# A change to a kernel

A Trainium2 kernel in Tile for eight cores. Each change is traced through the code before it is run; then its result is given, and at the end why.

## The reference

~~~python
import numpy as np
import jax
import jax.numpy as jnp
def _softmax(x, axis=-1):
    return jax.nn.softmax(x, axis=axis)
def _gelu(x):
    return jax.nn.gelu(x, approximate=True)
def _silu(x):
    return jax.nn.silu(x)
def _sigmoid(x):
    return jax.nn.sigmoid(x)
def _layernorm(x, axis=-1, eps=1e-05):
    m = jnp.mean(x, axis=axis, keepdims=True)
    v = jnp.var(x, axis=axis, keepdims=True)
    return (x - m) / jnp.sqrt(v + eps)
def _scatter_add(tgt, idx, src, axis=0):
    return tgt.at[idx].add(src)
def _segment_sum(src, seg, n):
    return jax.ops.segment_sum(src, seg, n)
kernel_name = 'mk_cond_seq_d1_seqx_r4_d685b3'
def setup_float32(seed: int=0):
    np.random.seed(seed)
    _w = jnp.asarray
    def _rec_inputs():
        import jax
        import jax.numpy as jnp
        _rk = jax.random.key(0)
        x = -0.0003482 + 1 * jax.random.normal(jax.random.fold_in(_rk, 1), (8, 256, 288), jnp.float32)
        _lenS = 256 - jax.random.randint(jax.random.fold_in(_rk, 7), (8,), 0, max(1, 256 // 4) + 1, jnp.int32)
        _lenS2 = 256 - jax.random.randint(jax.random.fold_in(_rk, 8), (8,), 0, max(1, 256 // 4) + 1, jnp.int32)
        cond_1152 = 0.00257642 + 1.0011 * jax.random.normal(jax.random.fold_in(_rk, 11), (8, 288), jnp.float32)
        return (x, cond_1152)
    x, cond_1152 = _rec_inputs()
    def _L0_cond_setup():
        import jax, jax.numpy as jnp
        import numpy as np
        H = 288
        NH = 16
        HD = H // NH
        MLP = int(H * 4.0)
        EPS = 1e-06
        def _ln(z, scale=None):
            m = jnp.mean(z, axis=-1, keepdims=True)
            v = jnp.mean(jnp.square(z - m), axis=-1, keepdims=True)
            y = (z - m) * jax.lax.rsqrt(v + EPS)
            if scale is not None:
                y = y * scale
            return y
        key = jax.random.key(0)
        ks = jax.random.split(key, 16)
        B, N = (16, 256)
        x = jax.random.normal(ks[0], (B, N, H), dtype=jnp.float32)
        c = jax.random.normal(ks[1], (B, H), dtype=jnp.float32)
        def xav(k, fan_in, fan_out):
            lim = np.sqrt(6.0 / (fan_in + fan_out))
            return jax.random.uniform(k, (fan_in, fan_out), jnp.float32, -lim, lim)
        w_mod = 0.02 * jax.random.normal(ks[2], (H, 6 * H), dtype=jnp.float32)
        b_mod = 0.02 * jax.random.normal(ks[3], (6 * H,), dtype=jnp.float32)
        w_qkv = xav(ks[4], H, 3 * H)
        b_qkv = jnp.zeros((3 * H,), jnp.float32)
        g_q = jnp.ones((HD,), jnp.float32)
        g_k = jnp.ones((HD,), jnp.float32)
        w_proj = xav(ks[5], H, H)
        b_proj = jnp.zeros((H,), jnp.float32)
        w1 = xav(ks[6], H, MLP)
        b1 = jnp.zeros((MLP,), jnp.float32)
        w2 = xav(ks[7], MLP, H)
        b2 = jnp.zeros((H,), jnp.float32)
        return dict(x=x, c=c, w_mod=w_mod, b_mod=b_mod, w_qkv=w_qkv, b_qkv=b_qkv, g_q=g_q, g_k=g_k, w_proj=w_proj, b_proj=b_proj, w1=w1, b1=b1, w2=w2, b2=b2)
    _L0_cond_all = _L0_cond_setup()
    _L0_cond_in = {k: v for k, v in _L0_cond_all.items() if k in ('w_mod', 'b_mod', 'w_qkv', 'b_qkv', 'g_q', 'g_k', 'w_proj', 'b_proj', 'w1', 'b1', 'w2', 'b2')}
    del _L0_cond_all
    return {'x': x, 'cond_1152': cond_1152, 'L0_cond_w_mod': _L0_cond_in['w_mod'], 'L0_cond_b_mod': _L0_cond_in['b_mod'], 'L0_cond_w_qkv': _L0_cond_in['w_qkv'], 'L0_cond_b_qkv': _L0_cond_in['b_qkv'], 'L0_cond_g_q': _L0_cond_in['g_q'], 'L0_cond_g_k': _L0_cond_in['g_k'], 'L0_cond_w_proj': _L0_cond_in['w_proj'], 'L0_cond_b_proj': _L0_cond_in['b_proj'], 'L0_cond_w1': _L0_cond_in['w1'], 'L0_cond_b1': _L0_cond_in['b1'], 'L0_cond_w2': _L0_cond_in['w2'], 'L0_cond_b2': _L0_cond_in['b2']}
def reference_float32(x, cond_1152, L0_cond_w_mod, L0_cond_b_mod, L0_cond_w_qkv, L0_cond_b_qkv, L0_cond_g_q, L0_cond_g_k, L0_cond_w_proj, L0_cond_b_proj, L0_cond_w1, L0_cond_b1, L0_cond_w2, L0_cond_b2):
    import jax
    import jax.numpy as jnp
    def _L0_cond_ref(x, c, w_mod, b_mod, w_qkv, b_qkv, g_q, g_k, w_proj, b_proj, w1, b1, w2, b2):
        import jax, jax.numpy as jnp
        import numpy as np
        H = 288
        NH = 16
        HD = H // NH
        MLP = int(H * 4.0)
        EPS = 1e-06
        def _ln(z, scale=None):
            m = jnp.mean(z, axis=-1, keepdims=True)
            v = jnp.mean(jnp.square(z - m), axis=-1, keepdims=True)
            y = (z - m) * jax.lax.rsqrt(v + EPS)
            if scale is not None:
                y = y * scale
            return y
        B, N, _ = x.shape
        mod = jax.nn.swish(c) @ w_mod + b_mod
        sh_msa, sc_msa, g_msa, sh_mlp, sc_mlp, g_mlp = jnp.split(mod, 6, axis=1)
        xn = _ln(x) * (1 + sc_msa[:, None, :]) + sh_msa[:, None, :]
        qkv = xn @ w_qkv + b_qkv
        qkv = qkv.reshape(B, N, 3, NH, HD).transpose(2, 0, 3, 1, 4)
        q, k, v = (qkv[0], qkv[1], qkv[2])
        q = _ln(q, g_q)
        k = _ln(k, g_k)
        attn = jax.nn.softmax(jnp.einsum('bhqd,bhkd->bhqk', q, k) * HD ** (-0.5), axis=-1)
        o = jnp.einsum('bhqk,bhkd->bhqd', attn, v)
        o = o.transpose(0, 2, 1, 3).reshape(B, N, H) @ w_proj + b_proj
        x = x + g_msa[:, None, :] * o
        xn2 = _ln(x) * (1 + sc_mlp[:, None, :]) + sh_mlp[:, None, :]
        h = jax.nn.gelu(xn2 @ w1 + b1, approximate=True)
        x = x + g_mlp[:, None, :] * (h @ w2 + b2)
        return x
    x = _L0_cond_ref(x, cond_1152, L0_cond_w_mod, L0_cond_b_mod, L0_cond_w_qkv, L0_cond_b_qkv, L0_cond_g_q, L0_cond_g_k, L0_cond_w_proj, L0_cond_b_proj, L0_cond_w1, L0_cond_b1, L0_cond_w2, L0_cond_b2)
    return x
_drawn_inputs = setup_float32
def setup_float32(seed=0):
    import zlib
    import numpy as np
    out = dict(_drawn_inputs(seed))
    spreads = {'L0_cond_b_qkv': (0.0, 0.392),
     'L0_cond_g_q': (1.0, 0.6),
     'L0_cond_g_k': (1.0, 0.6),
     'L0_cond_b_proj': (0.0, 0.399),
     'L0_cond_b1': (0.0, 0.519),
     'L0_cond_b2': (0.0, 0.429)}
    factors = {'L0_cond_b_mod': 5.117}
    for name, (base, spread) in spreads.items():
        noise = np.random.default_rng([zlib.crc32(name.encode()), seed]).standard_normal(out[name].shape)
        drawn = base * np.exp(spread * noise) if base else spread * noise
        out[name] = jnp.asarray(drawn.astype(out[name].dtype))
    for name, factor in factors.items():
        out[name] = (out[name] * factor).astype(out[name].dtype)
    return out
def setup_inputs():
    return {k: jnp.asarray(v).astype(jnp.bfloat16) for k, v in setup_float32(0).items()}
def reference(**inputs):
    out = reference_float32(**{k: v.astype(jnp.float32) for k, v in inputs.items()})
    return jax.tree.map(lambda v: v.astype(jnp.bfloat16), out)
~~~

## The kernel

This version passes the check below.

~~~python
import math
from concourse import bass, mybir
from concourse.libnrt import PhysicalAddress, get_fabric, logical_to_physical_core_id
F32 = mybir.dt.float32
BF16 = mybir.dt.bfloat16
I32 = mybir.dt.int32
ALU = mybir.AluOpType
ACTF = mybir.ActivationFunctionType
AX = mybir.AxisListType
ET = mybir.EngineType
N_CORES = 8
H = 288
NH = 16
HD = 18
MLP = 1152
KC = 96
NM = MLP // 128
EPS = 1e-6
SAFE_BOUND = 64.0
WA = 2 * H + 32
def input_shard_spec():
    cores = ("core_a", "core_b", "hbm")
    return {"x": (cores, None, None), "cond_1152": (cores, None)}
def bc(ap, dim, n):
    ap = ap.unsqueeze(dim)
    shape = list(ap.shape)
    shape[dim] = n
    return ap.broadcast_to(shape)
def row(ap):
    return ap.rearrange("(o n) -> o n", o=1)
def kp(k):
    return KC + 1 if k == 2 else KC
def kernel(tc, ins, outs):
    nc = tc.nc
    with (
        tc.sbuf_pool(name="sb", bufs=1) as sb,
        tc.sbuf_pool(name="prob", bufs=3) as prob,
        tc.psum_pool(name="ps", bufs=1) as ps,
    ):
        body(tc, nc, ins, outs[0], sb, prob, ps)
def body(tc, nc, ins, out, sb, prob, ps):
    x = ins["x"]
    c = ins["cond_1152"]
    w_mod, b_mod = ins["L0_cond_w_mod"], ins["L0_cond_b_mod"]
    w_qkv, b_qkv = ins["L0_cond_w_qkv"], ins["L0_cond_b_qkv"]
    g_q, g_k = ins["L0_cond_g_q"], ins["L0_cond_g_k"]
    w_proj, b_proj = ins["L0_cond_w_proj"], ins["L0_cond_b_proj"]
    w1, b1 = ins["L0_cond_w1"], ins["L0_cond_b1"]
    w2, b2 = ins["L0_cond_w2"], ins["L0_cond_b2"]
    pe, dve, act, pool = nc.tensor, nc.vector, nc.scalar, nc.gpsimd
    def S(shape, dt, name):
        return sb.tile(shape, dt, name=name)
    def P(bank, name, shape, dt=F32):
        return ps.tile(list(shape), dt, name=name, offset=2048 * bank)
    tok = [slice(0, 128), slice(128, 256)]
    xs = S([128, 2, H], BF16, "xs")
    cT = S([KC, 3], BF16, "cT")
    gqk = S([1, 2, HD], BF16, "gqk")
    wm = S([KC + 1, 3, 6 * H], BF16, "wm")
    wq = S([KC + 1, 3, 3 * H], BF16, "wq")
    wp = S([73, 4, H], BF16, "wp")
    w1s = S([KC + 1, 3, MLP], BF16, "w1s")
    w2s = S([128, NM, H], BF16, "w2s")
    b2b = S([128, H], BF16, "b2b")
    w_mod_v = w_mod.rearrange("(k p) n -> p k n", p=KC)
    w_qkv_v = w_qkv.rearrange("(k p) n -> p k n", p=KC)
    nc.sync.dma_start(out=xs[:], in_=x.rearrange("o (t p) h -> p (o t) h", p=128))
    nc.sync.dma_start(out=wq[0:KC, :, 0 : 2 * H], in_=w_qkv_v[:, :, 0 : 2 * H])
    nc.sync.dma_start(out=wm[KC : KC + 1, 2, :], in_=row(b_mod))
    nc.sync.dma_start(out=wq[KC : KC + 1, 2, :], in_=row(b_qkv))
    nc.sync.dma_start(out=gqk[:, 0, :], in_=row(g_q))
    nc.sync.dma_start(out=gqk[:, 1, :], in_=row(g_k))
    nc.sync.dma_start(out=wq[0:KC, :, 2 * H :], in_=w_qkv_v[:, :, 2 * H :])
    nc.sync.dma_start(out=wm[0:KC, :, WA:], in_=w_mod_v[:, :, WA:])
    wp_v = w_proj.rearrange("(a b c m) n -> b m a c n", a=2, b=2, c=2)
    for i in range(2):
        for j in range(2):
            nc.sync.dma_start(out=wp[36 * i : 36 * i + 36, 2 * j : 2 * j + 2, :], in_=wp_v[i, :, j])
    nc.sync.dma_start(out=w1s[0:KC], in_=w1.rearrange("(k p) n -> p k n", p=KC))
    nc.sync.dma_start(out=w2s[:], in_=w2.rearrange("(m p) n -> p m n", p=128))
    nc.sync.dma_start(out=wp[72:73, 3, :], in_=row(b_proj))
    nc.sync.dma_start(out=w1s[KC : KC + 1, 2, :], in_=row(b1))
    nc.sync.dma_start(out=b2b[:], in_=row(b2).broadcast_to([128, H]))
    eps = S([128, 1], F32, "eps")
    ident = S([128, 128], BF16, "ident")
    nhalf = S([128, NH], F32, "nhalf")
    mean128 = S([128, 128], BF16, "mean128")
    one1 = S([1, 1], F32, "one1")
    ebase = S([KC, 3], F32, "ebase")
    qk = S([128, 2, 2, 2, 8, 32], BF16, "qk")
    va = S([128, 2, NH, HD + 1], BF16, "va")
    xnT = [S([KC + 1, 3, 128], BF16, f"xnT{t}") for t in range(2)]
    xmT = [S([KC + 1, 3, 128], BF16, f"xmT{t}") for t in range(2)]
    oT = [S([128, 4, 128], BF16, f"oT{t}") for t in range(2)]
    sT = S([KC + 1, 3], BF16, "sT")
    sB = S([KC + 1, 3, 128], BF16, "sB")
    grow = S([1, 4, 32], F32, "grow")
    every = S([128, 2, N_CORES, H], BF16, "every")
    tiny = S([128, 1], F32, "tiny")
    with tc.manual_schedule(engines={ET.PE, ET.DVE, ET.Activation, ET.Pool}):
        with nc.allow_non_contiguous_dma(reason="288 elements"):
            act.dma_start(out=cT[:], in_=c.rearrange("o (k p) -> p (o k)", p=KC))
        act.dma_start(out=wm[0:KC, :, 0:WA], in_=w_mod_v[:, :, 0:WA])
        dve.memset(mean128[:], 1.0 / 128.0)
        dve.memset(eps[:], EPS)
        dve.memset(one1[:], 1.0)
        act.activation(out=tiny[:], in_=eps[:], func=ACTF.Sqrt)
        dve.memset(wq[KC : KC + 1, 0:2, 0 : 2 * H], 0.0)
        dve.memset(grow[:], 0.0)
        dve.memset(grow[:, :, 0:1], 1.0)
        pool.memset(ident[:], 1.0)
        pool.affine_select(
            out=ident[:], in_=ident[:], pattern=[[-1, 128]], compare_op=ALU.is_equal,
            fill=0.0, base=0, channel_multiplier=1,
        )
        pool.memset(ebase[:], math.e)
        pool.memset(sT[:], 1.0)
        pool.memset(nhalf[:], -0.5)
        for t in range(2):
            pool.memset(xnT[t][KC : KC + 1, 2, :], 1.0)
        dve.memset(qk[:].rearrange("p a b c d e -> p (a b c d e)"), 0.0)
        def keep_busy(n, dst, cols=512):
            for _ in range(n):
                pe.matmul(
                    dst[:, 0:cols], lhsT=mean128[:], rhs=bc(mean128[:], 1, 4)[:, 0 : cols // 128, :],
                    start=True, stop=True, skip_group_check=True,
                )
        busy = P(5, "busy", [128, 512])
        keep_busy(9, busy)
        st = S([128, 2, 6], F32, "st")
        mv = S([128, 2, 2], F32, "mv")
        sd = S([128, 2], F32, "sd")
        rs = S([128, 2], F32, "rs")
        nmr = S([128, 2], F32, "nmr")
        xc = [S([128, H], BF16, f"xc{t}") for t in range(2)]
        for t in range(2):
            dve.bn_stats(out=st[:, t, :], in_=xs[:, t, :])
        for t in range(2):
            dve.bn_aggr(out=mv[:, t, :], in_=st[:, t, :])
        act.activation(out=sd[:], in_=mv[:, :, 1], func=ACTF.Sqrt, bias=eps[:])
        dve.reciprocal(rs[:], sd[:])
        dve.scalar_tensor_tensor(out=nmr[:], in0=mv[:, :, 0], scalar=-1.0, in1=rs[:], op0=ALU.mult, op1=ALU.mult)
        act.activation(out=xc[1][:], in_=xs[:, 1, :], func=ACTF.Identity, bias=nmr[:, 1:2], scale=rs[:, 1:2])
        dve.tensor_scalar(
            out=xc[0][:], in0=xs[:, 0, :], scalar1=mv[:, 0, 0:1], scalar2=rs[:, 0:1], op0=ALU.subtract, op1=ALU.mult
        )
        nega = S([KC, 3], F32, "nega")
        ex = S([KC, 3], F32, "ex")
        sg = S([KC, 3], F32, "sg")
        pool.tensor_scalar(out=nega[:], in0=cT[:], scalar1=-1.0, scalar2=80.0, op0=ALU.mult, op1=ALU.min)
        pool.tensor_tensor(out=ex[:], in0=ebase[:], in1=nega[:], op=ALU.pow)
        dve.tensor_scalar(out=ex[:], in0=ex[:], scalar1=1.0, scalar2=None, op0=ALU.add)
        dve.reciprocal(sg[:], ex[:])
        dve.tensor_tensor(out=sT[0:KC], in0=sg[:], in1=cT[:], op=ALU.mult)
        xT_ps = [P(2 + t, f"xT{t}", [KC, 3, 128], BF16) for t in range(2)]
        for t in range(2):
            for k in range(3):
                pe.transpose(xT_ps[t][:, k, :], xc[t][:, k * KC : (k + 1) * KC], ident[:])
        wsum = S([KC + 1, 2, 3, 2, 8], F32, "wsum")
        wneg = S([KC + 1, 2, 3, 2, 8], BF16, "wneg")
        tree = S([KC + 1, 3, 8, 12], F32, "tree")
        def by_head(half, s):
            a = s * H + half * (H // 2)
            return wq[:, :, a : a + H // 2].rearrange("p k (g d) -> p k g d", d=HD)
        def means(half, s):
            dve.tensor_reduce(out=wsum[:, half, :, s], in_=by_head(half, s), axis=AX.X, op=ALU.add)
        def means_tree(half, s):
            w = by_head(half, s)
            pool.tensor_tensor(out=tree[:, :, :, 0:9], in0=w[:, :, :, 0:9], in1=w[:, :, :, 9:18], op=ALU.add)
            pool.tensor_tensor(out=tree[:, :, :, 9:12], in0=tree[:, :, :, 0:3], in1=tree[:, :, :, 3:6], op=ALU.add)
            pool.tensor_tensor(out=tree[:, :, :, 9:12], in0=tree[:, :, :, 9:12], in1=tree[:, :, :, 6:9], op=ALU.add)
            pool.tensor_tensor(out=tree[:, :, :, 9], in0=tree[:, :, :, 9], in1=tree[:, :, :, 10], op=ALU.add)
            pool.tensor_tensor(out=wsum[:, half, :, s], in0=tree[:, :, :, 9], in1=tree[:, :, :, 11], op=ALU.add)
        def means_scale(half):
            dve.tensor_scalar(
                out=wneg[:, half].rearrange("p a b c -> p (a b c)"), in0=wsum[:, half].rearrange("p a b c -> p (a b c)"),
                scalar1=-1.0 / HD, scalar2=None, op0=ALU.mult,
            )
        means_tree(0, 0)
        means(0, 1)
        means_scale(0)
        means_tree(1, 0)
        pool.tensor_copy(sB[:], bc(sT[:], 2, 128))
        modv = S([KC, 12], F32, "modv")
        def mod_cols(dst, j0, bank):
            mp = P(bank, f"mod_ps{dst}", [128, 6])
            for j in range(6):
                a = (j0 + j) * KC
                w = min(128, 6 * H - a)
                for k in range(3):
                    pe.matmul(
                        mp[0:w, j : j + 1], lhsT=wm[0 : kp(k), k, a : a + w], rhs=sT[0 : kp(k), k : k + 1],
                        start=(k == 0), stop=(k == 2),
                    )
            return mp
        def mod_evac(mp, dst):
            dve.tensor_copy(modv[:, dst : dst + 3], mp[0:KC, 0:3])
            dve.tensor_scalar(
                out=modv[:, dst + 3 : dst + 6], in0=mp[0:KC, 3:6], scalar1=1.0, scalar2=None, op0=ALU.add
            )
        keep_busy(2, busy)
        mp = mod_cols(0, 0, 4)
        keep_busy(4, busy)
        mod_evac(mp, 0)
        def modulate(dst, src_ps, o, k, on_act):
            sc, sh = modv[:, o + 3 + k : o + 4 + k], modv[:, o + k : o + k + 1]
            if on_act:
                act.activation(out=dst[0:KC, k, :], in_=src_ps[:, k, :], func=ACTF.Identity, bias=sh, scale=sc)
            else:
                dve.tensor_scalar(
                    out=dst[0:KC, k, :], in0=src_ps[:, k, :], scalar1=sc, scalar2=sh, op0=ALU.mult, op1=ALU.add
                )
        for k in range(3):
            modulate(xnT[0], xT_ps[0], 0, k, False)
            modulate(xnT[1], xT_ps[1], 0, k, True)
        means(1, 1)
        means_scale(1)
        gg = S([1, HD], F32, "gg")
        gvec = S([128, 1], F32, "gvec")
        gmax = S([1, 1], F32, "gmax")
        unsafe = S([1, 1], I32, "unsafe")
        def gains():
            dve.scalar_tensor_tensor(
                out=gg[:], in0=gqk[:, 0, :], scalar=HD**-0.5, in1=gqk[:, 1, :], op0=ALU.mult, op1=ALU.mult
            )
            dve.tensor_reduce(out=gmax[:], in_=gg[:], axis=AX.X, op=ALU.max, apply_absolute_value=True)
            dve.tensor_scalar(
                out=unsafe[:], in0=gmax[:], scalar1=float(HD), scalar2=SAFE_BOUND, op0=ALU.mult, op1=ALU.is_gt
            )
            dve.tensor_copy(grow[:, :, 1 : HD + 1], bc(gg[:], 1, 4))
            gv_ps = P(4, "gv_ps", [128, 1])
            pe.matmul(gv_ps[:], lhsT=grow[:].rearrange("p a b -> p (a b)"), rhs=one1[:], start=True, stop=True)
            dve.tensor_copy(gvec[:], gv_ps[:])
        HH = H // 2
        sq = S([128, 2, 2, 2 * HH], F32, "sq")
        ss = S([128, 2, 2, NH], F32, "ss")
        sdk = S([128, 2, 2, NH], F32, "sdk")
        rqk = S([128, 2, 2, NH], F32, "rqk")
        def heads(ap):
            return ap.rearrange("p (h d) -> p h d", d=HD)
        def project(half, t, pq):
            for k in range(3):
                pe.matmul(
                    pq[:, 0:H].rearrange("p (s e) -> p s e", s=2), lhsT=xnT[t][0 : kp(k), k, :],
                    rhs=wq[0 : kp(k), k, 0 : 2 * H].rearrange("p (s a e) -> p s a e", s=2, a=2)[:, :, half],
                    start=(k == 0), stop=False,
                )
            for k in range(3):
                pe.matmul(
                    heads(pq[:, 0:H]), lhsT=xnT[t][0 : kp(k), k, :],
                    rhs=bc(wneg[0 : kp(k), half, k].rearrange("p s h -> p (s h)"), 2, HD), start=False, stop=(k == 2),
                )
        def sumsq(half, t):
            dve.tensor_reduce(out=ss[:, half, t], in_=heads(sq[:, half, t]), axis=AX.X, op=ALU.add)
        def normed(half, t, pq):
            dve.tensor_tensor(
                out=qk[:, half, t].rearrange("p s h d -> p (s h) d")[:, :, 1 : HD + 1],
                in0=heads(pq[:, 0:H]), in1=bc(rqk[:, half, t], 2, HD), op=ALU.mult,
            )
        kT = S([128, 4, 256], BF16, "kT")
        qT = S([128, 4, 256], BF16, "qT")
        def flip(half, t, bank, name):
            f = P(bank, name, [128, 2, 2, 128], BF16)
            for s in (1, 0):
                for g in range(2):
                    pe.transpose(
                        f[:, s, g, :], qk[:, half, t, s, 4 * g : 4 * g + 4, :].rearrange("p h d -> p (h d)"), ident[:]
                    )
            return f
        def evac_k(half, t, f):
            dve.tensor_scalar(
                out=kT[:, 2 * half : 2 * half + 2, tok[t]], in0=f[:, 1], scalar1=gvec[:], scalar2=None, op0=ALU.mult
            )
        def evac_q(half, t, f):
            dve.tensor_copy(qT[:, 2 * half : 2 * half + 2, tok[t]], f[:, 0])
        def fallback():
            nmax = S([128, 2, 2, 8], F32, "nmax")
            for half in range(2):
                for t in range(2):
                    pq = P(0, f"f_{half}{t}", [128, 512])
                    project(half, t, pq)
                    dve.tensor_copy(sq[:, half, t], pq[:, 0:H])
                    dve.tensor_tensor(out=sq[:, half, t], in0=sq[:, half, t], in1=sq[:, half, t], op=ALU.mult)
                    sumsq(half, t)
                    pool.tensor_scalar(
                        out=sdk[:, half, t], in0=ss[:, half, t], scalar1=1.0 / HD, scalar2=EPS,
                        op0=ALU.mult, op1=ALU.add,
                    )
                    pool.tensor_tensor(out=rqk[:, half, t], in0=sdk[:, half, t], in1=nhalf[:], op=ALU.pow)
                    normed(half, t, pq)
                    f = flip(half, t, 1, f"f_f{half}{t}")
                    evac_k(half, t, f)
                    evac_q(half, t, f)
                for t in range(2):
                    for h in range(8):
                        g, j = 2 * half + h // 4, h % 4
                        fp = P(6 + h % 2, f"f_s{half}{t}{h}", [128, 512])
                        pe.matmul(
                            fp[:, 0:256], lhsT=qT[32 * j : 32 * j + 32, g, tok[t]],
                            rhs=kT[32 * j : 32 * j + 32, g, :], start=True, stop=True,
                        )
                        dve.tensor_reduce(
                            out=nmax[:, half, t, h : h + 1], in_=fp[:, 0:256], axis=AX.X, op=ALU.max, negate=True
                        )
            for half in range(2):
                dve.tensor_copy(qk[:, half, :, 0, :, 0:1], nmax[:, half].unsqueeze(3))
        gains()
        flag = nc.values_load(
            unsafe[0:1, 0:1], engines=(ET.PE, ET.DVE, ET.Pool), min_val=0, max_val=1,
            skip_runtime_bounds_check_because="is_gt writes 0 or 1",
        )
        with tc.If(flag > 0, preferred_fallthrough_block=False):
            fallback()
        pool.memset(va[:, :, :, HD : HD + 1], 1.0)
        for t in range(2):
            pool.memset(oT[t][:], 1.0)
            pool.memset(xmT[t][KC : KC + 1, 2, :], 1.0)
        pq = {}
        def square(half, t):
            act.activation(out=sq[:, half, t], in_=pq[half, t][:, 0:H], func=ACTF.Square)
        def project_v(t):
            vp = P(2 + t, f"v_ps{t}", [128, H])
            for k in range(3):
                pe.matmul(
                    vp[:], lhsT=xnT[t][0 : kp(k), k, :], rhs=wq[0 : kp(k), k, 2 * H : 3 * H],
                    start=(k == 0), stop=(k == 2),
                )
            return vp
        for half in range(2):
            for t in range(2):
                pq[half, t] = P(6 * half + t, f"pq{half}{t}", [128, 512])
                project(half, t, pq[half, t])
        vp = [project_v(t) for t in range(2)]
        square(0, 0)
        sumsq(0, 0)
        square(0, 1)
        sumsq(0, 1)
        act.activation(out=sdk[:, 0], in_=ss[:, 0], func=ACTF.Sqrt, bias=eps[:], scale=1.0 / HD)
        square(1, 0)
        dve.reciprocal(rqk[:, 0], sdk[:, 0])
        act.activation(out=tiny[:], in_=eps[:], func=ACTF.Exp)
        square(1, 1)
        normed(0, 0, pq[0, 0])
        normed(0, 1, pq[0, 1])
        busy = P(5, "busy1", [128, 512])
        keep_busy(3, busy)
        fl = [flip(0, 0, 0, "fA0")]
        keep_busy(1, busy, 128)
        fl.append(flip(0, 1, 1, "fA1"))
        evac_k(0, 0, fl[0])
        evac_q(0, 0, fl[0])
        evac_k(0, 1, fl[1])
        act.activation(out=va[:, 0, :, 0:HD], in_=heads(vp[0][:]), func=ACTF.Copy)
        dve.tensor_copy(va[:, 1, :, 0:HD], heads(vp[1][:]))
        evac_q(0, 1, fl[1])
        nv = S([128, 2 * NH * 2], F32, "nv")
        ny = S([128, 2 * NH * 2], F32, "ny")
        na = S([128, 2 * NH * 2], F32, "na")
        def newton(half):
            v, y, a = nv[:, 0 : 2 * NH], ny[:, 0 : 2 * NH], na[:, 0 : 2 * NH]
            dve.tensor_scalar(
                out=v, in0=ss[:, half].rearrange("p t h -> p (t h)"), scalar1=1.0 / HD, scalar2=EPS,
                op0=ALU.mult, op1=ALU.add,
            )
            dve.tensor_scalar(
                out=a.bitcast(I32), in0=v.bitcast(I32), scalar1=1, scalar2=None, op0=ALU.arith_shift_right
            )
            dve.tensor_scalar(
                out=y.bitcast(I32), in0=a.bitcast(I32), scalar1=-1.0, scalar2=float(0x5F3759DF),
                op0=ALU.mult, op1=ALU.add,
            )
            for i in range(3):
                dve.tensor_tensor(out=a, in0=y, in1=y, op=ALU.mult)
                dve.scalar_tensor_tensor(out=a, in0=a, scalar=-0.5, in1=v, op0=ALU.mult, op1=ALU.mult)
                dst = rqk[:, half].rearrange("p t h -> p (t h)") if i == 2 else y
                dve.scalar_tensor_tensor(out=dst, in0=a, scalar=1.5, in1=y, op0=ALU.add, op1=ALU.mult)
        steps = [(t, gp, jp) for gp in range(2) for t in range(2) for jp in range(2)]
        sp, pt, op, ob_ps = {}, {}, {}, {}
        def spare(n, tile, lo, cols=192):
            for _ in range(n):
                pe.matmul(
                    tile[:, lo : lo + cols], lhsT=mean128[:], rhs=bc(mean128[:, 0:64], 1, 3)[:, 0 : cols // 64, :],
                    start=True, stop=True, skip_group_check=True,
                )
        def scores(n):
            t, gp, jp = steps[n]
            sp[n] = P(2 + 2 * (n % 2), f"s_ps{n}", [128, 2, 2, 2, 128])
            for gi in range(2):
                for kt in range(2):
                    for ji in range(2):
                        j, g = 2 * jp + ji, 2 * gp + gi
                        pe.matmul(
                            sp[n][:, ji, gi, kt, :], lhsT=kT[32 * j : 32 * j + 32, g, tok[kt]],
                            rhs=qT[32 * j : 32 * j + 32, g, tok[t]], start=True, stop=True,
                        )
        def expo(n):
            pt[n] = prob.tile([128, 2, 2, 2, 128], BF16, name="pt")
            act.activation(out=pt[n][:], in_=sp[n][:], func=ACTF.Exp)
        def attend(n):
            t, gp, jp = steps[n]
            if t not in op:
                ob_ps[t] = P(t, f"o_ps{t}", [128, 512])
                op[t] = ob_ps[t][:, 0 : NH * (HD + 1)].rearrange(
                    "p (a b c d e) -> p a b c d e", a=2, b=2, c=2, d=2
                )
            for ji in range(2):
                for gi in range(2):
                    h = 8 * gp + 4 * gi + 2 * jp + ji
                    for kt in range(2):
                        pe.matmul(
                            op[t][:, gp, gi, jp, ji, :], lhsT=pt[n][:, ji, gi, kt, :], rhs=va[:, kt, h, :],
                            start=(kt == 0), stop=(kt == 1),
                        )
        rec = [S([128, 4, 2, 2], F32, f"rec{t}") for t in range(2)]
        on = [S([128, 4, 2, 2, HD], BF16, f"on{t}") for t in range(2)]
        def normalise(n):
            t, gp, jp = steps[n]
            i = 2 * gp + jp
            dve.reciprocal(rec[t][:, i], op[t][:, gp, :, jp, :, HD])
            dve.tensor_tensor(
                out=on[t][:, i], in0=op[t][:, gp, :, jp, :, 0:HD], in1=bc(rec[t][:, i], 3, HD), op=ALU.mult
            )
        def out_T(t, lo, hi, bank):
            f = P(bank, f"oT_ps{t}{lo}", [72, hi - lo, 128], BF16)
            for i in range(lo, hi):
                pe.transpose(f[:, i - lo, :], on[t][:, i].rearrange("p a b d -> p (a b d)"), ident[:])
            dve.tensor_copy(oT[t][0:72, lo:hi], f[:])
        x1 = {}
        def residual(t):
            x1[t] = P(6 + t, f"x1_{t}", [128, 512])
            pe.matmul(x1[t][:, 0:H], lhsT=ident[:], rhs=xs[:, t, :], start=True, stop=False, skip_group_check=True)
        def proj(t, lo, hi):
            for k in range(lo, hi):
                n = 73 if k == 3 else 72
                pe.matmul(
                    x1[t][:, 0:H], lhsT=oT[t][0:n, k, :], rhs=wp[0:n, k, :],
                    start=False, stop=(k == 3), skip_group_check=True,
                )
        st2 = [S([128, 6], F32, f"st2{t}") for t in range(2)]
        mv2 = [S([128, 2], F32, f"mv2{t}") for t in range(2)]
        rs2 = [S([128, 1], F32, f"rs2{t}") for t in range(2)]
        xc2 = [S([128, H], BF16, f"xc2{t}") for t in range(2)]
        dg = [S([128, 128], BF16, f"dg{t}") for t in range(2)]
        def norm2(t):
            dve.bn_stats(out=st2[t][:], in_=x1[t][:, 0:H])
            dve.bn_aggr(out=mv2[t][:], in_=st2[t][:])
            dve.tensor_scalar(out=rs2[t][:], in0=mv2[t][:, 1:2], scalar1=EPS, scalar2=None, op0=ALU.add)
            pool.tensor_tensor(out=rs2[t][:], in0=rs2[t][:], in1=nhalf[:, 0:1], op=ALU.pow)
            dve.tensor_scalar(
                out=xc2[t][:], in0=x1[t][:, 0:H], scalar1=mv2[t][:, 0:1], scalar2=None, op0=ALU.subtract
            )
            dve.tensor_scalar(out=dg[t][:], in0=ident[:], scalar1=rs2[t][:], scalar2=None, op0=ALU.mult)
        def mlp_T(t, banks):
            f = [P(banks[i], f"xT2_{t}{i}", [KC, 2, 128]) for i in range(2)]
            for k in (0, 2, 1):
                pe.matmul(
                    f[k // 2][:, k % 2, :], lhsT=xc2[t][:, k * KC : (k + 1) * KC], rhs=dg[t][:], start=True, stop=True
                )
            for k in (0, 2, 1):
                dst, src = xmT[t][0:KC, k, :], f[k // 2][:, k % 2, :]
                sc, sh = modv[:, 9 + k : 10 + k], modv[:, 6 + k : 7 + k]
                if k == 2:
                    act.activation(out=dst, in_=src, func=ACTF.Identity, bias=sh, scale=sc)
                else:
                    dve.tensor_scalar(out=dst, in0=src, scalar1=sc, scalar2=sh, op0=ALU.mult, op1=ALU.add)
        hT = [S([128, NM, 128], BF16, f"hT{t}") for t in range(2)]
        hp = {}
        def up(t, i, bank):
            hp[t, i] = P(bank, f"h_ps{t}{i}", [128, 3, 128])
            for m in range(3):
                for k in range(3):
                    pe.matmul(
                        hp[t, i][:, m, :], lhsT=w1s[0 : kp(k), k, (3 * i + m) * 128 : (3 * i + m + 1) * 128],
                        rhs=xmT[t][0 : kp(k), k, :], start=(k == 0), stop=(k == 2),
                    )
        def gelu(t, i):
            act.activation(out=hT[t][:, 3 * i : 3 * i + 3, :], in_=hp[t, i][:], func=ACTF.Gelu_apprx_tanh)
        ob = [S([128, H], BF16, f"ob{t}") for t in range(2)]
        def down_bias(t):
            pe.matmul(x1[t][:, 0:H], lhsT=mean128[:], rhs=b2b[:], start=False, stop=False, skip_group_check=True)
        def down(t, i):
            for m in range(3 * i, 3 * i + 3):
                pe.matmul(
                    x1[t][:, 0:H], lhsT=hT[t][:, m, :], rhs=w2s[:, m, :],
                    start=False, stop=(m == NM - 1), skip_group_check=True,
                )
        gate = S([128, 2, H], BF16, "gate")
        def gates(i, j0, bank):
            gp = P(bank, f"gate_ps{i}", [128, H])
            for k in range(3):
                pe.matmul(
                    gp[:], lhsT=sB[0 : kp(k), k, :], rhs=wm[0 : kp(k), k, j0 * H : (j0 + 1) * H],
                    start=(k == 0), stop=(k == 2),
                )
            return gp
        def warm(n, t):
            spare(n, ob_ps[t], 304)
        scores(0)
        expo(0)
        scores(1)
        expo(1)
        sumsq(1, 0)
        sumsq(1, 1)
        newton(1)
        normed(1, 0, pq[1, 0])
        normed(1, 1, pq[1, 1])
        scores(2)
        expo(2)
        attend(0)
        warm(4, 0)
        scores(3)
        expo(3)
        attend(1)
        warm(4, 0)
        fl = [flip(1, t, 6 + t, f"fB{t}") for t in range(2)]
        evac_k(1, 0, fl[0])
        evac_k(1, 1, fl[1])
        evac_q(1, 0, fl[0])
        evac_q(1, 1, fl[1])
        scores(4)
        expo(4)
        attend(2)
        warm(2, 1)
        mp = mod_cols(6, 9, 6)
        mod_evac(mp, 6)
        gp0 = gates(0, 2, 7)
        dve.tensor_copy(gate[:, 0, :], gp0[:])
        normalise(0)
        normalise(1)
        scores(5)
        expo(5)
        attend(3)
        gp1 = gates(1, 5, 6)
        dve.tensor_copy(gate[:, 1, :], gp1[:])
        warm(2, 1)
        dve.tensor_tensor(out=wp[0:72, 0:3], in0=wp[0:72, 0:3], in1=bc(gate[0:72, 0, :], 1, 3), op=ALU.mult)
        dve.tensor_tensor(out=wp[0:73, 3], in0=wp[0:73, 3], in1=gate[0:73, 0, :], op=ALU.mult)
        pool.tensor_tensor(out=b2b[:], in0=b2b[:], in1=gate[:, 1, :], op=ALU.mult)
        for m in range(3, NM):
            pool.tensor_tensor(out=w2s[:, m, :], in0=w2s[:, m, :], in1=gate[:, 1, :], op=ALU.mult)
        residual(0)
        scores(6)
        expo(6)
        attend(4)
        warm(3, 1)
        normalise(4)
        out_T(0, 0, 3, 7)
        proj(0, 0, 3)
        scores(7)
        expo(7)
        attend(5)
        warm(1, 1)
        normalise(5)
        out_T(0, 3, 4, 7)
        proj(0, 3, 4)
        residual(1)
        norm2(0)
        warm(2, 1)
        normalise(2)
        normalise(3)
        dve.tensor_tensor(out=w2s[:, 0:3], in0=w2s[:, 0:3], in1=bc(gate[:, 1, :], 1, 3), op=ALU.mult)
        attend(6)
        act.activation(out=tiny[:], in_=eps[:], func=ACTF.Gelu_apprx_tanh)
        normalise(6)
        out_T(1, 0, 3, 0)
        proj(1, 0, 3)
        attend(7)
        mlp_T(0, (2, 3))
        normalise(7)
        up(0, 0, 4)
        gelu(0, 0)
        out_T(1, 3, 4, 0)
        proj(1, 3, 4)
        up(0, 1, 5)
        gelu(0, 1)
        norm2(1)
        up(0, 2, 2)
        gelu(0, 2)
        down_bias(0)
        down(0, 0)
        down(0, 1)
        mlp_T(1, (0, 3))
        up(1, 0, 4)
        down(0, 2)
        gelu(1, 0)
        up(1, 1, 5)
        dve.tensor_copy(ob[0][:], x1[0][:, 0:H])
        gelu(1, 1)
        up(1, 2, 1)
        gelu(1, 2)
        down_bias(1)
        for i in range(3):
            down(1, i)
        dve.tensor_copy(ob[1][:], x1[1][:, 0:H])
    out_v = out.rearrange("r (t p) h -> p t r h", p=128)
    with tc.collective(replica_groups=[list(range(N_CORES))], shared_outs=[every[:]], sems=2) as cc:
        for arm in tc.SwitchCoreId([ET.Pool, ET.SP]):
            rank = arm.logical % 8
            def peer(r):
                phys = logical_to_physical_core_id(arm.logical - rank + r, arm.node_id_4)
                return PhysicalAddress.from_phys(phys, node_id=arm.node_id_4)
            def mask(a, b):
                return get_fabric().get_dma_mask(a.rid, int(a.se_id), b.rid, int(b.se_id))
            if rank == 0:
                n_eng = sum(bin(mask(peer(r), arm.pa)).count("1") for r in range(1, N_CORES))
                cc.wait_entry_barrier(synchronizes=[every[:]])
                for t in range(2):
                    nc.sync.dma_start(out=out_v[:, t, 0, :], in_=ob[t][:])
                    cc.wait_inc(cc.sems[t], n_eng, acquire=[every[:, t, 1:, :]])
                    nc.sync.dma_start(out=out_v[:, t, 1:, :], in_=every[:, t, 1:, :])
            else:
                dst = peer(0)
                for t in range(2):
                    cc.remote_dma(
                        every[:, t, rank, :], ob[t][:], remote_sem=cc.sems[t],
                        pid=dst.pnc, routing_id=dst.rid, dma_engine_mask=mask(arm.pa, dst),
                    )
~~~

## The check

Each version is built for the chip and then run in the instruction-level simulator with its race detector on. The run must end, and the outputs must be finite and agree with the reference within bounds. A version can fail by a data race, a semaphore race, a deadlock, NaN or inf, wrong values, a read of memory that it has not written, or a refusal by the build. The simulator fills memory that was never written with NaN and refuses most reads of bytes that still belong to an earlier tile. Tile gives a tile its slot at its first write; tiles of one tag take their slots in the order in which the code first writes them, while other ready work may be reordered; a deadlock over slots is found when the kernel is built. The race detector takes semaphore waits and drains, with what follows from them, as order. Queue order serves between TensorE's matmuls and transposes, except in the row-tile case below; on another engine it does not order a compute instruction's write after an earlier compute instruction's read, whatever the distance. It also counts as data races, when nothing orders them, two engines on one PSUM bank and 32-partition quadrant, reads included; two matmuls from different row tiles of one tiling mode into one bank and quadrant; and two Pool instructions in which different Q7 cores both read or both write the same 16 partitions, the cores being counted from each operand's start partition. A wait on an engine's compute instruction covers its earlier compute instructions. Most reads of SBUF or PSUM bytes last written under another tensor's name are refused, padding included.

## Change 1, to the kernel above

~~~diff
--- before.py
+++ after.py
@@ -66,10 +66,7 @@
     w_qkv_v = w_qkv.rearrange("(k p) n -> p k n", p=KC)
     nc.sync.dma_start(out=xs[:], in_=x.rearrange("o (t p) h -> p (o t) h", p=128))
     nc.sync.dma_start(out=wq[0:KC, :, 0 : 2 * H], in_=w_qkv_v[:, :, 0 : 2 * H])
-    nc.sync.dma_start(out=wm[KC : KC + 1, 2, :], in_=row(b_mod))
-    nc.sync.dma_start(out=wq[KC : KC + 1, 2, :], in_=row(b_qkv))
-    nc.sync.dma_start(out=gqk[:, 0, :], in_=row(g_q))
-    nc.sync.dma_start(out=gqk[:, 1, :], in_=row(g_k))
+    nc.sync.dma_start(out=wm[0:KC, :, 0:WA], in_=w_mod_v[:, :, 0:WA])
     nc.sync.dma_start(out=wq[0:KC, :, 2 * H :], in_=w_qkv_v[:, :, 2 * H :])
     nc.sync.dma_start(out=wm[0:KC, :, WA:], in_=w_mod_v[:, :, WA:])
     wp_v = w_proj.rearrange("(a b c m) n -> b m a c n", a=2, b=2, c=2)
@@ -100,7 +97,10 @@
     with tc.manual_schedule(engines={ET.PE, ET.DVE, ET.Activation, ET.Pool}):
         with nc.allow_non_contiguous_dma(reason="288 elements"):
             act.dma_start(out=cT[:], in_=c.rearrange("o (k p) -> p (o k)", p=KC))
-        act.dma_start(out=wm[0:KC, :, 0:WA], in_=w_mod_v[:, :, 0:WA])
+        act.dma_start(out=gqk[:, 0, :], in_=row(g_q))
+        act.dma_start(out=gqk[:, 1, :], in_=row(g_k))
+        act.dma_start(out=wq[KC : KC + 1, 2, :], in_=row(b_qkv))
+        act.dma_start(out=wm[KC : KC + 1, 2, :], in_=row(b_mod))
         dve.memset(mean128[:], 1.0 / 128.0)
         dve.memset(eps[:], EPS)
         dve.memset(one1[:], 1.0)
@@ -149,9 +149,21 @@
         sg = S([KC, 3], F32, "sg")
         pool.tensor_scalar(out=nega[:], in0=cT[:], scalar1=-1.0, scalar2=80.0, op0=ALU.mult, op1=ALU.min)
         pool.tensor_tensor(out=ex[:], in0=ebase[:], in1=nega[:], op=ALU.pow)
+        gg = S([1, HD], F32, "gg")
+        gvec = S([128, 1], F32, "gvec")
+        gmax = S([1, 1], F32, "gmax")
+        unsafe = S([1, 1], I32, "unsafe")
         dve.tensor_scalar(out=ex[:], in0=ex[:], scalar1=1.0, scalar2=None, op0=ALU.add)
+        dve.scalar_tensor_tensor(
+            out=gg[:], in0=gqk[:, 0, :], scalar=HD**-0.5, in1=gqk[:, 1, :], op0=ALU.mult, op1=ALU.mult
+        )
         dve.reciprocal(sg[:], ex[:])
+        dve.tensor_reduce(out=gmax[:], in_=gg[:], axis=AX.X, op=ALU.max, apply_absolute_value=True)
         dve.tensor_tensor(out=sT[0:KC], in0=sg[:], in1=cT[:], op=ALU.mult)
+        dve.tensor_scalar(
+            out=unsafe[:], in0=gmax[:], scalar1=float(HD), scalar2=SAFE_BOUND, op0=ALU.mult, op1=ALU.is_gt
+        )
+        dve.tensor_copy(grow[:, :, 1 : HD + 1], bc(gg[:], 1, 4))
         xT_ps = [P(2 + t, f"xT{t}", [KC, 3, 128], BF16) for t in range(2)]
         for t in range(2):
             for k in range(3):
@@ -178,7 +190,6 @@
             )
         means_tree(0, 0)
         means(0, 1)
-        means_scale(0)
         means_tree(1, 0)
         pool.tensor_copy(sB[:], bc(sT[:], 2, 128))
         modv = S([KC, 12], F32, "modv")
@@ -200,7 +211,11 @@
             )
         keep_busy(2, busy)
         mp = mod_cols(0, 0, 4)
-        keep_busy(4, busy)
+        flag = nc.values_load(
+            unsafe[0:1, 0:1], engines=(ET.PE, ET.DVE, ET.Pool), min_val=0, max_val=1,
+            skip_runtime_bounds_check_because="is_gt writes 0 or 1",
+        )
+        keep_busy(3, busy)
         mod_evac(mp, 0)
         def modulate(dst, src_ps, o, k, on_act):
             sc, sh = modv[:, o + 3 + k : o + 4 + k], modv[:, o + k : o + k + 1]
@@ -213,24 +228,11 @@
         for k in range(3):
             modulate(xnT[0], xT_ps[0], 0, k, False)
             modulate(xnT[1], xT_ps[1], 0, k, True)
+        means_scale(0)
+        gv_ps = P(4, "gv_ps", [128, 1])
+        pe.matmul(gv_ps[:], lhsT=grow[:].rearrange("p a b -> p (a b)"), rhs=one1[:], start=True, stop=True)
         means(1, 1)
-        means_scale(1)
-        gg = S([1, HD], F32, "gg")
-        gvec = S([128, 1], F32, "gvec")
-        gmax = S([1, 1], F32, "gmax")
-        unsafe = S([1, 1], I32, "unsafe")
-        def gains():
-            dve.scalar_tensor_tensor(
-                out=gg[:], in0=gqk[:, 0, :], scalar=HD**-0.5, in1=gqk[:, 1, :], op0=ALU.mult, op1=ALU.mult
-            )
-            dve.tensor_reduce(out=gmax[:], in_=gg[:], axis=AX.X, op=ALU.max, apply_absolute_value=True)
-            dve.tensor_scalar(
-                out=unsafe[:], in0=gmax[:], scalar1=float(HD), scalar2=SAFE_BOUND, op0=ALU.mult, op1=ALU.is_gt
-            )
-            dve.tensor_copy(grow[:, :, 1 : HD + 1], bc(gg[:], 1, 4))
-            gv_ps = P(4, "gv_ps", [128, 1])
-            pe.matmul(gv_ps[:], lhsT=grow[:].rearrange("p a b -> p (a b)"), rhs=one1[:], start=True, stop=True)
-            dve.tensor_copy(gvec[:], gv_ps[:])
+        dve.tensor_copy(gvec[:], gv_ps[:])
         HH = H // 2
         sq = S([128, 2, 2, 2 * HH], F32, "sq")
         ss = S([128, 2, 2, NH], F32, "ss")
@@ -304,11 +306,7 @@
                         )
             for half in range(2):
                 dve.tensor_copy(qk[:, half, :, 0, :, 0:1], nmax[:, half].unsqueeze(3))
-        gains()
-        flag = nc.values_load(
-            unsafe[0:1, 0:1], engines=(ET.PE, ET.DVE, ET.Pool), min_val=0, max_val=1,
-            skip_runtime_bounds_check_because="is_gt writes 0 or 1",
-        )
+        means_scale(1)
         with tc.If(flag > 0, preferred_fallthrough_block=False):
             fallback()
         pool.memset(va[:, :, :, HD : HD + 1], 1.0)
@@ -331,50 +329,37 @@
                 pq[half, t] = P(6 * half + t, f"pq{half}{t}", [128, 512])
                 project(half, t, pq[half, t])
         vp = [project_v(t) for t in range(2)]
+        def root(half):
+            act.activation(out=sdk[:, half], in_=ss[:, half], func=ACTF.Sqrt, bias=eps[:], scale=1.0 / HD)
         square(0, 0)
         sumsq(0, 0)
         square(0, 1)
         sumsq(0, 1)
-        act.activation(out=sdk[:, 0], in_=ss[:, 0], func=ACTF.Sqrt, bias=eps[:], scale=1.0 / HD)
+        root(0)
         square(1, 0)
+        square(1, 1)
+        sumsq(1, 0)
         dve.reciprocal(rqk[:, 0], sdk[:, 0])
+        normed(0, 0, pq[0, 0])
+        sumsq(1, 1)
+        root(1)
         act.activation(out=tiny[:], in_=eps[:], func=ACTF.Exp)
-        square(1, 1)
-        normed(0, 0, pq[0, 0])
         normed(0, 1, pq[0, 1])
         busy = P(5, "busy1", [128, 512])
-        keep_busy(3, busy)
         fl = [flip(0, 0, 0, "fA0")]
-        keep_busy(1, busy, 128)
+        keep_busy(2, busy)
         fl.append(flip(0, 1, 1, "fA1"))
         evac_k(0, 0, fl[0])
         evac_q(0, 0, fl[0])
         evac_k(0, 1, fl[1])
-        act.activation(out=va[:, 0, :, 0:HD], in_=heads(vp[0][:]), func=ACTF.Copy)
-        dve.tensor_copy(va[:, 1, :, 0:HD], heads(vp[1][:]))
+        keep_busy(3, busy)
+        for t in range(2):
+            dve.tensor_copy(va[:, t, :, 0:HD], heads(vp[t][:]))
         evac_q(0, 1, fl[1])
-        nv = S([128, 2 * NH * 2], F32, "nv")
-        ny = S([128, 2 * NH * 2], F32, "ny")
-        na = S([128, 2 * NH * 2], F32, "na")
-        def newton(half):
-            v, y, a = nv[:, 0 : 2 * NH], ny[:, 0 : 2 * NH], na[:, 0 : 2 * NH]
-            dve.tensor_scalar(
-                out=v, in0=ss[:, half].rearrange("p t h -> p (t h)"), scalar1=1.0 / HD, scalar2=EPS,
-                op0=ALU.mult, op1=ALU.add,
-            )
-            dve.tensor_scalar(
-                out=a.bitcast(I32), in0=v.bitcast(I32), scalar1=1, scalar2=None, op0=ALU.arith_shift_right
-            )
-            dve.tensor_scalar(
-                out=y.bitcast(I32), in0=a.bitcast(I32), scalar1=-1.0, scalar2=float(0x5F3759DF),
-                op0=ALU.mult, op1=ALU.add,
-            )
-            for i in range(3):
-                dve.tensor_tensor(out=a, in0=y, in1=y, op=ALU.mult)
-                dve.scalar_tensor_tensor(out=a, in0=a, scalar=-0.5, in1=v, op0=ALU.mult, op1=ALU.mult)
-                dst = rqk[:, half].rearrange("p t h -> p (t h)") if i == 2 else y
-                dve.scalar_tensor_tensor(out=dst, in0=a, scalar=1.5, in1=y, op0=ALU.add, op1=ALU.mult)
-        steps = [(t, gp, jp) for gp in range(2) for t in range(2) for jp in range(2)]
+        dve.reciprocal(rqk[:, 1], sdk[:, 1])
+        for t in range(2):
+            normed(1, t, pq[1, t])
+        steps = [(0, 0, 0), (0, 0, 1), (1, 0, 0), (0, 1, 0), (0, 1, 1), (1, 0, 1), (1, 1, 0), (1, 1, 1)]
         sp, pt, op, ob_ps = {}, {}, {}, {}
         def spare(n, tile, lo, cols=192):
             for _ in range(n):
@@ -499,79 +484,69 @@
         expo(0)
         scores(1)
         expo(1)
-        sumsq(1, 0)
-        sumsq(1, 1)
-        newton(1)
-        normed(1, 0, pq[1, 0])
-        normed(1, 1, pq[1, 1])
-        scores(2)
-        expo(2)
-        attend(0)
-        warm(4, 0)
-        scores(3)
-        expo(3)
-        attend(1)
-        warm(4, 0)
         fl = [flip(1, t, 6 + t, f"fB{t}") for t in range(2)]
         evac_k(1, 0, fl[0])
         evac_k(1, 1, fl[1])
         evac_q(1, 0, fl[0])
         evac_q(1, 1, fl[1])
-        scores(4)
-        expo(4)
-        attend(2)
-        warm(2, 1)
+        scores(2)
+        expo(2)
+        attend(0)
         mp = mod_cols(6, 9, 6)
         mod_evac(mp, 6)
+        scores(3)
+        expo(3)
+        attend(1)
         gp0 = gates(0, 2, 7)
         dve.tensor_copy(gate[:, 0, :], gp0[:])
         normalise(0)
         normalise(1)
+        scores(4)
+        expo(4)
+        attend(2)
+        gp1 = gates(1, 5, 6)
+        dve.tensor_copy(gate[:, 1, :], gp1[:])
+        pool.tensor_tensor(out=b2b[:], in0=b2b[:], in1=gate[:, 1, :], op=ALU.mult)
+        for m in range(4, NM):
+            pool.tensor_tensor(out=w2s[:, m, :], in0=w2s[:, m, :], in1=gate[:, 1, :], op=ALU.mult)
+        dve.tensor_tensor(out=wp[0:72, 0:3], in0=wp[0:72, 0:3], in1=bc(gate[0:72, 0, :], 1, 3), op=ALU.mult)
+        dve.tensor_tensor(out=wp[0:73, 3], in0=wp[0:73, 3], in1=gate[0:73, 0, :], op=ALU.mult)
         scores(5)
         expo(5)
         attend(3)
-        gp1 = gates(1, 5, 6)
-        dve.tensor_copy(gate[:, 1, :], gp1[:])
-        warm(2, 1)
-        dve.tensor_tensor(out=wp[0:72, 0:3], in0=wp[0:72, 0:3], in1=bc(gate[0:72, 0, :], 1, 3), op=ALU.mult)
-        dve.tensor_tensor(out=wp[0:73, 3], in0=wp[0:73, 3], in1=gate[0:73, 0, :], op=ALU.mult)
-        pool.tensor_tensor(out=b2b[:], in0=b2b[:], in1=gate[:, 1, :], op=ALU.mult)
-        for m in range(3, NM):
-            pool.tensor_tensor(out=w2s[:, m, :], in0=w2s[:, m, :], in1=gate[:, 1, :], op=ALU.mult)
         residual(0)
+        residual(1)
+        normalise(3)
+        spare(3, x1[1], 304)
         scores(6)
         expo(6)
         attend(4)
-        warm(3, 1)
         normalise(4)
-        out_T(0, 0, 3, 7)
-        proj(0, 0, 3)
+        spare(3, x1[1], 304)
+        out_T(0, 0, 4, 0)
+        proj(0, 0, 4)
+        norm2(0)
         scores(7)
         expo(7)
+        spare(2, x1[1], 304)
         attend(5)
-        warm(1, 1)
+        normalise(2)
         normalise(5)
-        out_T(0, 3, 4, 7)
-        proj(0, 3, 4)
-        residual(1)
-        norm2(0)
-        warm(2, 1)
-        normalise(2)
-        normalise(3)
-        dve.tensor_tensor(out=w2s[:, 0:3], in0=w2s[:, 0:3], in1=bc(gate[:, 1, :], 1, 3), op=ALU.mult)
+        dve.tensor_tensor(out=w2s[:, 0:4], in0=w2s[:, 0:4], in1=bc(gate[:, 1, :], 1, 4), op=ALU.mult)
+        act.activation(out=tiny[:], in_=eps[:], func=ACTF.Gelu_apprx_tanh)
+        spare(2, x1[1], 304)
         attend(6)
-        act.activation(out=tiny[:], in_=eps[:], func=ACTF.Gelu_apprx_tanh)
+        mlp_T(0, (2, 3))
         normalise(6)
         out_T(1, 0, 3, 0)
+        attend(7)
         proj(1, 0, 3)
-        attend(7)
-        mlp_T(0, (2, 3))
         normalise(7)
         up(0, 0, 4)
         gelu(0, 0)
-        out_T(1, 3, 4, 0)
+        out_T(1, 3, 4, 1)
+        up(0, 1, 5)
         proj(1, 3, 4)
-        up(0, 1, 5)
         gelu(0, 1)
         norm2(1)
         up(0, 2, 2)
@@ -580,8 +555,8 @@
         down(0, 0)
         down(0, 1)
         mlp_T(1, (0, 3))
+        down(0, 2)
         up(1, 0, 4)
-        down(0, 2)
         gelu(1, 0)
         up(1, 1, 5)
         dve.tensor_copy(ob[0][:], x1[0][:, 0:H])
~~~

### Trace

1. The hunks, in order.
 - Sync DMA list: `wm[0:KC, :, 0:WA]` joins it; the b_mod, b_qkv, g_q and g_k rows leave.
 - Act queue: those four rows are issued there instead.
 - Gains arithmetic (`gg`, `gmax`, `unsafe`, `grow`) moves up among the DVE sigmoid steps.
 - `means_scale(0)`, `means_scale(1)`, `values_load` and `gv_ps` (bank 4) move; one `keep_busy` on bank 5 shrinks.
 - Norm block: `root(1)` with a reciprocal replaces `newton`; both `va` copies go to DVE; `steps` is reordered.
 - Attention block: the `warm` calls on `ob_ps` (banks 0, 1) go; `spare(.., x1[1], 304)` comes (bank 7); `residual(1)` moves up; `out_T(0, 0, 4, 0)` uses bank 0 and `out_T(1, 3, 4, 1)` bank 1; the w2s split is now 4 and 5.
 - Tail: `down(0, 2)` goes ahead of `up(1, 0, 4)`.

2. DMA rows. Are all bytes that are read still written? `by_head` reads 97 partitions of `wq`. Rows 0..95 come from sync; row 96 for k=0,1 comes from the DVE memset; row 96 for k=2 comes from `act.dma_start(out=wq[KC : KC + 1, 2, :]`. `mod_cols(0, 0, 4)` reads columns up to 5*96+128 = 608 = WA, inside the moved DMA, and row 96 of k=2 from the b_mod DMA. All are written under the same names before the readers in program order, so Tile sees the dependencies. Closed.

3. Gains moved up. `gg` reads `gqk`, loaded by the act DMAs. `grow` was zeroed and its column 0 set to 1 earlier by DVE, and `grow[:, :, 1 : HD + 1]` takes [1,4,18]. `unsafe` is written before `nc.values_load`. That load stops PE, DVE and Pool only until a DVE op that sits earlier on DVE's queue and needs nothing after the load. No cycle. `tc.If` still follows the load, and `means_scale(1)` precedes it, so `fallback` finds `wneg` complete.

4. Bank 4. `gv_ps` is first written after `mod_cols` filled `mod_ps0` and after `mod_evac(mp, 0)` in code order. The DVE copy into `gvec` follows before `scores(1)` takes banks 4-5. Closed.

5. Norm block. Can ACT and DVE wait on each other? ACT: square 00, 01, root 0, square 10, 11, root 1, Exp. DVE: sumsq 00, 01, 10, reciprocal 0, normed 00, sumsq 11, normed 01. root 0 needs sumsq 01; sumsq 10 needs square 10, which follows root 0; root 1 needs sumsq 11, which needs square 11. Every wait points backward. `sdk[:, 1]` is written by root 1 before `dve.reciprocal(rqk[:, 1], sdk[:, 1])`, and `newton` has no remaining caller. Banks 6, 7 are read by `normed(1, t, ..)` before `fB0`, `fB1` are written there.

6. New `steps`: n=0 (0,0,0), 1 (0,0,1), 2 (1,0,0), 3 (0,1,0), 4 (0,1,1), 5 (1,0,1), 6 (1,1,0), 7 (1,1,1). With `i = 2 * gp + jp`, t=0 gets i=0..3 from n=0,1,3,4; t=1 gets i=0,1,2,3 from n=2,5,6,7. `out_T(0, 0, 4, 0)` follows normalise 0,1,3,4. `out_T(1, 0, 3, 0)` follows normalise 2,5,6. `out_T(1, 3, 4, 1)` follows normalise 7. Scores 3 needs g=2,3, and the half-1 evacuations precede it. Closed.

7. Slots. `pt` has three: expo(3) needs attend(0), which stands before scores(3) on PE; expo(7) needs attend(4), already issued. Score banks: scores(n) reuses the pair of n-2, whose expo was issued earlier. No deadlock.

8. Banks 0 and 1. Does `oT_ps00` enter bank 0 while `o_ps0` is still wanted? The last accesses to `o_ps0` are attend(4) and normalise(4), and no `warm(.., 0)` call is left. Bank 1: `o_ps1` ends with normalise(7), ahead of `out_T(1, 3, 4, 1)`. `mlp_T(1, (0, 3))` comes after `oT_ps10` was copied out, and `up(1, 2, 1)` after `oT_ps13`. Closed.

9. Banks 6 and 7. Bank 6: fB0, mod_ps6, gate_ps1, then x1_0, each evacuated first. Bank 7: fB1, gate_ps0, then x1_1. No stale bytes are read.

10. What do the spare matmuls do to bank 7? `residual(1)` issues `pe.matmul(x1[t][:, 0:H], lhsT=ident[:], rhs=xs[:, t, :], start=True, stop=False, ...)`: columns 0..287 hold xs, and their written bits are set. Then `spare(3, x1[1], 304)` issues three matmuls into columns 304..495 with `start=True, stop=True`. The tile is [128, 512] F32 at offset 2048*7, which is exactly one 2 KiB bank, and `lhsT=mean128[:]` gives 128 output partitions, so all four quadrants are covered. The Trainium skill's page "PSUM — Partial Sum Buffer" states that a first matmul clears the written bits over the whole bank on the quadrants it writes, whichever columns it writes, and leaves the data. Columns 0..287 therefore keep xs with their bits clear.

11. Is anything between the last spare and `proj(1, 0, 3)` going to set those bits again? The spares are 3, 3, 2 and 2 in number, the last just before `attend(6)`. After that PE runs attend(6), mlp_T(0) on banks 2 and 3, out_T(1, 0, 3) on bank 0, and attend(7) on bank 1. None of these touches bank 7. Then `proj(1, 0, 3)` with k=0 writes `x1[t][:, 0:H]` with `start=False`. Where the bit is clear, the same page gives an overwrite. The residual is replaced by the k=0 product; k=1, 2, 3 then add.

12. Was the same call harmless before? The old filler was `spare(n, ob_ps[t], 304)`. In that bank every attend group runs `start=(kt == 0)` to `stop=(kt == 1)` without a filler in between, so no open sum was cut. Here the group on `x1[1]` stays open from `residual(1)` across all ten spares, and `skip_group_check=True` on both sides withholds the group check's objection.

13. Effect: `x1[1]` becomes attention projection plus bias without x for tokens 128..255. `norm2(1)` normalises the wrong row, and `ob[1]` lacks x, whose spread is about 1. All values are finite, since layer norm adds EPS. `x1[0]` in bank 6 has no filler after `residual(0)` and is right.

14. Remaining places. `gate` scaling: DVE covers w2s 0..3 and Pool 4..8, once each, before `down`. In the tail, `down(0, 2)` needs gelu(0, 2) only, and `up(1, 0, 4)` waits on gelu(0, 0). The collective is unchanged.

15. Weighing: no race, deadlock, unwritten read or refusal was found on the printed lines. The lost residual follows from PE program order alone, on every schedule. The forecast is finite wrong values in the second half of the tokens on every core.

Verdict before the run: it gives wrong values (chance of passing: 5 in 100).

### Result

The version gave wrong values.

~~~text
AssertionError: relative error 6.988418e-01 > 2e-2
assert 0.6988417627147412 < 0.02
~~~

## Trying a fix

Steps 10 to 12 of the trace found this fault. The relative error 6.988418e-01 against 2e-2 is `x1[1]` losing `xs`: ten spare matmuls with `start=True` clear bank 7's written bits after `residual(1)`, so `proj(1, 0, 3)` overwrites. A repair must open that sum after the last spare.

~~~diff
--- before.py
+++ after.py
@@ -413,5 +413,6 @@
         x1 = {}
         def residual(t):
-            x1[t] = P(6 + t, f"x1_{t}", [128, 512])
+            if t not in x1:
+                x1[t] = P(6 + t, f"x1_{t}", [128, 512])
             pe.matmul(x1[t][:, 0:H], lhsT=ident[:], rhs=xs[:, t, :], start=True, stop=False, skip_group_check=True)
         def proj(t, lo, hi):
@@ -516,5 +517,5 @@
         attend(3)
         residual(0)
-        residual(1)
+        x1[1] = P(7, "x1_1", [128, 512])
         normalise(3)
         spare(3, x1[1], 304)
@@ -536,4 +537,5 @@
         act.activation(out=tiny[:], in_=eps[:], func=ACTF.Gelu_apprx_tanh)
         spare(2, x1[1], 304)
+        residual(1)
         attend(6)
         mlp_T(0, (2, 3))
~~~

All ten spares now precede `residual(1)`, whose `start=True` writes columns 0 to 287 and sets their bits; nothing touches bank 7 again before `proj(1, 0, 3)`, so `xs` stays in the sum. The tile is still one bank at offset 2048 * 7, and its first write still waits for `gate_ps0` to be copied out. Fillers and the new schedule remain. The only risk is a second fault that the wrong values hid; none shows in the printed lines. Chance of passing: 90 in 100.

The patched version passed the check.

The pass confirms that `xs` reaches `x1[1]` once `residual(1)` follows the last filler; the patched version was not run on a chip. The patch cures the fault. The try's sentence that a repair must open that sum after the last spare was too strict: fillers sent to a bank with no open sum would also leave its bits alone. The patch gives up only the early place of `residual(1)`: the ten fillers and the rest of the change stay. The three hunks were tested together. The printed code shows no other open sum with a filler in its bank.

## Why change 1 failed

The deciding rule, from the Trainium skill's page on PSUM, is that a matmul with `start=True` clears the written bits of the whole 2 KiB bank in each quadrant it writes, and not the data. Before the change the attention block's fillers went to `ob_ps`, between closed attend groups, and none followed `residual(1)` into bank 7. A chip would be harmed too: the page reports this clearing as measured, with no error raised.

The trace in hindsight. The forecast of finite wrong values was right, and steps 10 and 11 decided it. Step 12's contrast with `ob_ps` holds as well.

Recounted: ten fillers; 304 + 192 = 496, so the last column is 495; WA = 608. Step 3's finding of no cycle stands. The patched version keeps the moved gains, the DMA rows and the `steps` order, and its pass bears out steps 2 to 8 in the simulator for the path that the run took; the printed messages do not show whether `fallback` ran.

To carry over. When filler matmuls with `start=True` are moved into a PSUM bank, check whether any accumulation there is still open: disjoint columns do not protect it, because the clear covers the whole bank in the quadrants written.
